# A change to a kernel

A Trainium2 kernel in Tile for eight cores. Each change is traced through the code before it is run; then its result is given, and at the end why.

## The kernel

This version passes the check below. Lines that stand in the diff are not repeated here, as marked.

~~~python
from concourse import mybir
import concourse.bass as bass
BF = mybir.dt.bfloat16
F32 = mybir.dt.float32
ALU = mybir.AluOpType
ACT = mybir.ActivationFunctionType
AX = mybir.AxisListType
LN_EPS = 1e-5
# ... lines 9 to 14 stand in the diff
    nc = tc.nc
    x = ins["x"]
    out = outs[0]
# ... lines 18 to 76 stand in the diff
        V.tensor_copy(cmat32[:], cmat[:])
        b16 = cp.tile([128, 8, 16], BF, name="b16")
        G.affine_select(out=b16[:], in_=ones[:].rearrange("p (a b) -> p a b", a=8), compare_op=ALU.is_ge, fill=0.0,
                        base=0, pattern=[[-16, 8], [0, 16]], channel_multiplier=1)
        G.affine_select(out=b16[:], in_=b16[:], compare_op=ALU.is_ge, fill=0.0,
                        base=15, pattern=[[16, 8], [0, 16]], channel_multiplier=-1)
        parm = cp.tile([128, 2], F32, name="parm")
        for p in range(2):
            V.reduce_sum(parm[:, p:p + 1], b16[:, p::2, 0], axis=AX.X)
        id64 = cp.tile([128, 64], BF, name="id64")
        V.tensor_add(id64[:], ident[:, 0:64], ident[:, 64:128])
        halfo = cp.tile([128, 2, 65], BF, name="halfo")
        V.memset(halfo[:], 0.0)
        V.memset(halfo[0:64, 0, :], 1.0)
        V.memset(halfo[64:128, 1, :], 1.0)
        oexp = cp.tile([65, 2, 2, 16], BF, name="oexp")
# ... lines 93 to 175 stand in the diff
        for w in range(NW):
            c_ = cp.tile([128, 3, 9], BF, name=f"cnt{w}")
            V.memset(c_[:, :, 8:9], 1.0)
            cnt.append(c_)
# ... lines 180 to 206 stand in the diff
            S.activation(rstd[:], rstd[:], ACT.Exp, scale=-0.5)
# ... lines 208 to 232 stand in the diff
                S.copy(vex[w][:, p, :, :, p, :], vp[:, :, :, p, :])
            if w == 0:
# ... lines 235 to 287 stand in the diff
                             start=p == 0, stop=p == 1, tile_position=(0, 32 * r), skip_group_check=True)
            for i in range(NI):
                for p in range(2):
                    for r in range(4):
# ... lines 292 to 318 stand in the diff
            tt = [(slice(0, NP, 2), 128), (slice(1, NP, 2), 128)]
# ... lines 320 to 348 stand in the diff
            ind = wp.tile([128, nt, 2], F32, name="ind")
            V.tensor_tensor(ind[:, :, 0], lgs[:, :, 0], lgs[:, :, 1], ALU.is_ge)
            V.tensor_tensor(ind[:, :, 1], lgs[:, :, 1], lgs[:, :, 0], ALU.is_gt)
            m1 = wp.tile([128, nt, 2], F32, name="m1")
            V.tensor_reduce(m1[:], ev, axis=AX.X, op=ALU.max)
# ... lines 354 to 411 stand in the diff
            cc.wait_inc(recv, 16, acquire=[every[:]])
        ov = out.rearrange("(r b) s c -> r b s c", r=8)
        for w in range(NW):
            for i in range(NI):
                b = w * NI + i
                (nc.sync if b % 2 else S).dma_start(
                    out=ov[:, b, 1:65, :].rearrange("r (p e) c -> p r (e c)", e=2),
                    in_=every[32 * i:32 * i + 32, :, 2 * w:2 * w + 2, :].rearrange("p r a c -> p r (a c)"))
        nc.sync.dma_start(out=ov[:, :, 0, :].rearrange("r b c -> b r c"), in_=every[0:8, :, 4, :])
~~~

## The check

Each version is built for the chip and then run in the instruction-level simulator with its race detector on. The run must end, and the outputs must be finite and agree with the reference within bounds. A version can fail by a data race, a semaphore race, a deadlock, NaN or inf, wrong values, a read of memory that it has not written, or a refusal by the build. The simulator fills memory that was never written with NaN and refuses most reads of bytes that still belong to an earlier tile. Tile gives a tile its slot at its first write; tiles of one tag take their slots in the order in which the code first writes them, while other ready work may be reordered; a deadlock over slots is found when the kernel is built.

## Change 1, to the kernel above

~~~diff
--- before.py
+++ after.py
@@ -9,6 +9,9 @@
 NI = 4
 NW = 2
 SEQ = 65
+L = NI * SEQ
+NP = NI * 64
+H = NI // 2
 def input_shard_spec():
     return {"x": (("core_a", "core_b", "hbm"), None, None, None)}
 def kernel(tc, ins, outs):
@@ -18,59 +21,70 @@
     V, S, G, T = nc.vector, nc.scalar, nc.gpsimd, nc.tensor
     with tc.sbuf_pool(name="const", bufs=1) as cp, \
             tc.sbuf_pool(name="work", bufs=2) as wp, \
-            tc.psum_pool(name="ptok", bufs=1) as ptok, \
             tc.psum_pool(name="pbig", bufs=2) as pbig, \
-            tc.psum_pool(name="psml", bufs=2) as psml:
-        W = cp.tile([128, 128 * 56], BF, name="W")
-        S.dma_start(out=W[:, :2352], in_=ins["L0_tok_W"][:, :])
-        xt = [cp.tile([128, NI // 2, 3584], BF, name=f"xt{w}") for w in range(NW)]
-        k = 0
-        for w in range(NW):
+            tc.psum_pool(name="psml", bufs=4) as psml:
+        def big(name):
+            return pbig.tile([128, 2, 512], F32, name=name, tag="big")
+        def sml(shape, dt, name):
+            return psml.tile(shape, dt, name=name, tag="m")
+        W = cp.tile([128, 106 * 56], BF, name="W")
+        nc.sync.dma_start(out=W[:, :2352], in_=ins["L0_tok_W"][:, :])
+        xt = [[cp.tile([128, H, 3584], BF, name=f"xt{w}{hf}") for hf in range(2)] for w in range(NW)]
+        def load_x(w, engs):
+            k = 0
             for i in range(NI):
-                hf, j = divmod(i, NI // 2)
+                hf, j = divmod(i, H)
                 for c in range(3):
-                    eng = nc.sync if k % 3 else S
+                    eng = engs[k % len(engs)]
                     k += 1
                     eng.dma_start(
-                        out=xt[w][64 * hf + 14 * c:64 * hf + 14 * (c + 1), j, :].rearrange("p (a b) -> p a b", a=8),
+                        out=xt[w][hf][64 * hf + 14 * c:64 * hf + 14 * (c + 1), j, :].rearrange("p (a b) -> p a b", a=8),
                         in_=x[w * NI + i, c].rearrange("(a p e) w -> p a (e w)", a=8, e=2))
-        V.memset(W[:, 2352:3584], 0.0)
-        V.memset(W[:, 3584 + 2352:], 0.0)
-        V.tensor_copy(W[:, 3584:3584 + 2352], W[:, 0:2352])
+        load_x(0, [S, nc.sync])
+        load_x(1, [nc.sync])
         ident = cp.tile([128, 128], BF, name="ident")
         G.memset(ident[:], 0.0)
         G.affine_select(out=ident[:], in_=ident[:], compare_op=ALU.not_equal, fill=1.0, base=0,
                         pattern=[[-1, 128]], channel_multiplier=1)
+        ones = cp.tile([128, 128], BF, name="ones")
+        V.memset(ones[:], 1.0)
+        wz = cp.tile([128, 512], BF, name="wz")
+        V.memset(wz[:], 0.0)
+        V.memset(W[:, 2352:3584], 0.0)
         vec = cp.tile([32, 128], BF, name="vec")
-        G.memset(vec[:], 0.0)
+        V.memset(vec[:], 0.0)
+        wu = big("wu")
+        for k in range(10):
+            T.matmul(wu[:, k % 2, :], lhsT=ones[:], rhs=wz[:], start=True, stop=True)
+        pe = cp.tile([65, 128], BF, name="pe")
+        G.dma_start(out=pe[:], in_=ins["L0_tok_pos_embed"][:, :])
         rows = ["L0_tok_b", None, "L0_attn_bq", "L0_attn_bk", "L0_attn_bv", "L0_attn_bo", "L0_ffn_ln_scale", "L0_ffn_ln_bias"]
         for r, n in enumerate(rows):
             src = ins["L0_tok_class_token"][:, :] if n is None else ins[n][:].unsqueeze(0)
             G.dma_start(out=vec[r:r + 1, :], in_=src)
-        G.dma_start(out=vec[8:10, :], in_=ins["L0_ffn_group_gate_w"][:, :])
-        G.dma_start(out=vec[10:18, :], in_=ins["L0_ffn_expert_gate_w"][:, :])
-        pe = cp.tile([65, 128], BF, name="pe")
-        G.dma_start(out=pe[:], in_=ins["L0_tok_pos_embed"][:, :])
         wqkvo = cp.tile([128, 4, 128], BF, name="wqkvo")
         for r, n in enumerate(["L0_attn_Wq", "L0_attn_Wk", "L0_attn_Wv", "L0_attn_Wo"]):
             G.dma_start(out=wqkvo[:, r, :], in_=ins[n][:, :])
+        G.dma_start(out=vec[8:10, :], in_=ins["L0_ffn_group_gate_w"][:, :])
+        G.dma_start(out=vec[10:18, :], in_=ins["L0_ffn_expert_gate_w"][:, :])
         grow = cp.tile([1, 10], BF, name="grow")
         G.dma_start(out=grow[:, 0:2], in_=ins["L0_ffn_group_bias"][:].unsqueeze(0))
         G.dma_start(out=grow[:, 2:10], in_=ins["L0_ffn_expert_bias"][:].unsqueeze(0))
         win = cp.tile([128, 2, 4, 128], BF, name="win")
-        G.dma_start(out=win[:, 0], in_=ins["L0_ffn_shared_in_w"].rearrange("(a p) c -> p a c", p=128))
-        G.dma_start(out=win[:, 1], in_=ins["L0_ffn_expert_in_w"].rearrange("(a p) c -> p a c", p=128))
+        nc.sync.dma_start(out=win[:, 1], in_=ins["L0_ffn_expert_in_w"].rearrange("(a p) c -> p a c", p=128))
+        nc.sync.dma_start(out=win[:, 0], in_=ins["L0_ffn_shared_in_w"].rearrange("(a p) c -> p a c", p=128))
+        wex = cp.tile([128, 8, 256], BF, name="wex")
+        nc.sync.dma_start(out=wex[:], in_=ins["L0_ffn_expert_out_weight"].rearrange("e c k -> c e k"))
         wso = cp.tile([128, 256], BF, name="wso")
-        G.dma_start(out=wso[:], in_=ins["L0_ffn_shared_out_w"][:, :])
-        wex = cp.tile([128, 8, 256], BF, name="wex")
-        G.dma_start(out=wex[:], in_=ins["L0_ffn_expert_out_weight"].rearrange("e c k -> c e k"))
+        nc.sync.dma_start(out=wso[:], in_=ins["L0_ffn_shared_out_w"][:, :])
         eb = cp.tile([9, 128], BF, name="eb")
         G.dma_start(out=eb[0:8, :], in_=ins["L0_ffn_expert_out_bias"][:, :])
         G.dma_start(out=eb[8:9, :], in_=ins["L0_ffn_shared_out_b"][:].unsqueeze(0))
-        ones = cp.tile([128, 128], BF, name="ones")
-        V.memset(ones[:], 1.0)
+        S.preload_act_table_set("natural_log_exp_and_others")
         onem = cp.tile([128, 128], BF, name="onem")
         V.memset(onem[:], 1.0 / 128)
+        onem32 = cp.tile([128, 128], F32, name="onem32")
+        V.memset(onem32[:], 1.0 / 128)
         cmat = cp.tile([128, 128], BF, name="cmat")
         V.tensor_sub(cmat[:], ident[:], onem[:])
         cmat32 = cp.tile([128, 128], F32, name="cmat32")
@@ -93,83 +107,21 @@
         V.memset(oexp[:], 0.0)
         for p in range(2):
             V.memset(oexp[:, p, p, :], 1.0)
-        lt = cp.tile([128, 4, 4], F32, name="lt")
-        G.affine_select(out=lt[:], in_=ones[:, 0:16].rearrange("p (a b) -> p a b", a=4), compare_op=ALU.is_gt,
+        thr = cp.tile([128, 4, 4], F32, name="thr")
+        V.memset(thr[:], -1e-37)
+        G.affine_select(out=thr[:], in_=thr[:], compare_op=ALU.is_gt,
                         fill=0.0, base=0, pattern=[[1, 4], [-1, 4]], channel_multiplier=0)
-        S.preload_act_table_set("natural_log_exp_and_others")
         epsc = cp.tile([128, 3], F32, name="epsc")
-        V.memset(epsc[:, 2:3], 1e-6)
         V.memset(epsc[:, 0:1], LN_EPS)
         V.memset(epsc[:, 1:2], LN_EPS * LN_EPS / (1.0 + LN_EPS))
-        WT = cp.tile([128, 56, 128], BF, name="WT")
-        Wv = W[:].rearrange("p (m s) -> p m s", s=56)
-        for g in range(7):
-            pt = pbig.tile([128, 8, 128], BF, name="pt", tag="big")
-            for u in range(8):
-                s = g * 8 + u
-                T.transpose(pt[:, u, :], Wv[:, :, s], ident[:])
-            if g % 2:
-                V.tensor_copy(WT[:, g * 8:(g + 1) * 8, :], pt[:])
-            else:
-                S.copy(WT[:, g * 8:(g + 1) * 8, :], pt[:])
-        pv = psml.tile([128, 96], BF, name="pv", tag="m")
-        T.transpose(pv[:, 0:32], vec[:, :], ident[0:32, 0:32])
-        colf = cp.tile([128, 32], F32, name="colf")
-        V.tensor_copy(colf[:], pv[:, 0:32])
-        gT = cp.tile([128, 10], BF, name="gT")
-        V.tensor_copy(gT[:], pv[:, 8:18])
-        gT32 = cp.tile([128, 10], F32, name="gT32")
-        lbb = cp.tile([128, 1], BF, name="lbb")
-        V.tensor_copy(lbb[:], colf[:, 7:8])
-        bo2 = cp.tile([128, 1], F32, name="bo2")
-        ls2 = cp.tile([128, 1], F32, name="ls2")
-        V.tensor_scalar_mul(ls2[:], colf[:, 6:7], (1.0 + LN_EPS) ** -0.5)
-        V.tensor_scalar_mul(gT32[:], colf[:, 8:18], ls2[:])
-        pg = psml.tile([1, 10], F32, name="pg", tag="m")
-        T.matmul(pg[:], lhsT=lbb[:], rhs=gT[:], start=True, stop=True)
-        grow32 = cp.tile([1, 10], F32, name="grow32")
-        V.tensor_add(grow32[:], pg[:], grow[:])
+        V.memset(epsc[:, 2:3], 1e-6)
         ones32 = cp.tile([1, 128], F32, name="ones32")
         V.memset(ones32[:], 1.0)
-        pv2 = psml.tile([128, 66], BF, name="pv2", tag="m")
-        T.transpose(pv2[:, 0:65], pe[:, :], ident[0:65, 0:65])
-        peT = cp.tile([128, 65], BF, name="peT")
-        V.tensor_copy(peT[:], pv2[:, 0:65])
-        ccol = cp.tile([128, 1], F32, name="ccol")
-        V.tensor_mul(ccol[:], colf[:, 1:2], peT[:, 0:1])
-        wT = cp.tile([128, 4, 128], BF, name="wT")
-        pt = pbig.tile([128, 8, 128], BF, name="pt", tag="big")
-        for r in range(4):
-            T.transpose(pt[:, r, :], wqkvo[:, r, :], ident[:])
-        V.tensor_copy(wT[:], pt[:, 0:4, :])
-        bvb = cp.tile([128, 1], BF, name="bvb")
-        V.tensor_copy(bvb[:], colf[:, 4:5])
-        pb = psml.tile([128, 1], F32, name="pb", tag="m")
-        T.matmul(pb[:], lhsT=wT[:, 3, :], rhs=bvb[:], start=True, stop=True)
-        V.tensor_add(bo2[:], pb[:], colf[:, 5:6])
-        winT = cp.tile([128, 8, 128], BF, name="winT")
-        pt = pbig.tile([128, 8, 128], BF, name="pt", tag="big")
-        for r in range(8):
-            T.transpose(pt[:, r, :], win[:, r // 4, r % 4, :], ident[:])
-        S.copy(winT[:], pt[:])
-        soT = cp.tile([128, 2, 128], BF, name="soT")
-        pt = pbig.tile([128, 8, 128], BF, name="pt", tag="big")
-        for r in range(2):
-            T.transpose(pt[:, r, :], wso[:, r * 128:(r + 1) * 128], ident[:])
-        S.copy(soT[:], pt[:, 0:2, :])
-        exT = cp.tile([128, 2, 8, 128], BF, name="exT")
-        for kc in range(2):
-            pt = pbig.tile([128, 8, 128], BF, name="pt", tag="big")
-            for e in range(8):
-                T.transpose(pt[:, e, :], wex[:, e, kc * 128:(kc + 1) * 128], ident[:])
-            S.copy(exT[:, kc], pt[:])
-        hT = [cp.tile([128, NI, SEQ], F32, name=f"hT{w}") for w in range(NW)]
-        for w in range(NW):
-            V.tensor_copy(hT[w][:, :, 0], ccol[:].broadcast_to([128, NI]))
         vex = [cp.tile([65, 2, NI, 4, 2, 16], BF, name=f"vex{w}") for w in range(NW)]
         for w in range(NW):
             G.memset(vex[w][:], 0.0)
-        NP = NI * 64
+        hT = [cp.tile([128, NI, SEQ], F32, name=f"hT{w}") for w in range(NW)]
+        hb = [cp.tile([128, NI, SEQ], BF, name=f"hb{w}") for w in range(NW)]
         h2 = [cp.tile([128, NP + (NI * NW if w == NW - 1 else 0)], F32, name=f"h2{w}") for w in range(NW)]
         qcm = cp.tile([128, 8], BF, name="qcm")
         cnt = []
@@ -180,27 +132,76 @@
         mine = cp.tile([128, 5, 128], BF, name="mine")
         V.memset(mine[:, 4, :], 0.0)
         every = cp.tile([128, 8, 5, 128], BF, name="every")
-        for w in range(NW):
-            L = NI * SEQ
-            last = w == NW - 1
-            H = NI // 2
-            tps = []
-            for hf in range(2):
-                tps.append(ptok.tile([128, H, 64], F32, name=f"tok{hf}"))
-            xv = [xt[w][64 * hf:64 * hf + 42].rearrange("p i (a e x j) -> p i a e x j", a=8, e=2, x=8) for hf in range(2)]
+        V.tensor_copy(W[:, 3584:3584 + 1400], W[:, 0:1400])
+        S.copy(W[:, 3584 + 1400:3584 + 2352], W[:, 1400:2352])
+        WT = cp.tile([128, 56, 128], BF, name="WT")
+        Wv = W[:].rearrange("p (m s) -> p m s", s=56)
+        for g in range(7):
+            pt = sml([128, 8, 128], BF, "pt")
+            for u in range(8):
+                T.transpose(pt[0:106, u, :], Wv[:, :, g * 8 + u], ident[:])
+            if g % 2:
+                S.copy(WT[0:106, g * 8:(g + 1) * 8, :], pt[0:106])
+            else:
+                V.tensor_copy(WT[0:106, g * 8:(g + 1) * 8, :], pt[0:106])
+        def tokens_mm(w):
+            tps = [sml([128, H, 64], F32, f"tok{hf}") for hf in range(2)]
+            xv = [xt[w][hf][64 * hf:64 * hf + 42].rearrange("p i (a e x j) -> p i a e x j", a=8, e=2, x=8) for hf in range(2)]
             for s in range(56):
                 for hf in range(2):
                     T.matmul(tps[hf][:].rearrange("p i (a x) -> p i a x", a=8), lhsT=WT[64 * hf:64 * hf + 42, s, :],
                              rhs=xv[hf][:, :, :, s // 28, :, s % 28], start=s == 0, stop=s == 55)
-            for hf in range(2):
-                V.scalar_tensor_tensor(out=hT[w][:, hf * H:(hf + 1) * H, 1:65], in0=tps[hf][:], scalar=colf[:, 0:1],
-                                       in1=peT[:, 1:65].unsqueeze(1).broadcast_to([128, H, 64]), op0=ALU.add, op1=ALU.mult)
-            hflat = hT[w][:].rearrange("p i s -> p (i s)")
-            hc = psml.tile([128, L], F32, name="hc", tag="m")
-            T.matmul(hc[:], lhsT=cmat32[:], rhs=hflat, start=True, stop=True)
+            return tps
+        def tokens_out(w, tps):
+            for dst in (hb[w], hT[w]):
+                for hf in range(2):
+                    V.scalar_tensor_tensor(out=dst[:, hf * H:(hf + 1) * H, 1:65], in0=tps[hf][:], scalar=colf[:, 0:1],
+                                           in1=peT[:, 1:65].unsqueeze(1).broadcast_to([128, H, 64]), op0=ALU.add, op1=ALU.mult)
+        tps0 = tokens_mm(0)
+        pv = sml([128, 96], BF, "pv")
+        T.transpose(pv[:, 0:32], vec[:, :], ident[0:32, 0:32])
+        colf = cp.tile([128, 32], F32, name="colf")
+        V.tensor_copy(colf[:], pv[:, 0:32])
+        gT = cp.tile([128, 10], BF, name="gT")
+        V.tensor_copy(gT[:], pv[:, 8:18])
+        pv2 = sml([128, 66], BF, "pv2")
+        T.transpose(pv2[:, 0:65], pe[:, :], ident[0:65, 0:65])
+        peT = cp.tile([128, 65], BF, name="peT")
+        V.tensor_copy(peT[:], pv2[:, 0:65])
+        ccol = cp.tile([128, 1], F32, name="ccol")
+        V.tensor_mul(ccol[:], colf[:, 1:2], peT[:, 0:1])
+        for w in range(NW):
+            V.tensor_copy(hT[w][:, :, 0], ccol[:].broadcast_to([128, NI]))
+            V.tensor_copy(hb[w][:, :, 0], ccol[:].broadcast_to([128, NI]))
+        wT = cp.tile([128, 4, 128], BF, name="wT")
+        pt = sml([128, 4, 128], BF, "ptq")
+        for r in range(4):
+            T.transpose(pt[:, r, :], wqkvo[:, r, :], ident[:])
+        S.copy(wT[:], pt[:, 0:4, :])
+        bvb = cp.tile([128, 2], BF, name="bvb")
+        V.tensor_copy(bvb[:, 0:1], colf[:, 4:5])
+        V.tensor_copy(bvb[:, 1:2], colf[:, 7:8])
+        bo2 = cp.tile([128, 1], F32, name="bo2")
+        pb = sml([128, 16], F32, "pb")
+        T.matmul(pb[:, 0:1], lhsT=wT[:, 3, :], rhs=bvb[:, 0:1], start=True, stop=True)
+        V.tensor_add(bo2[:], pb[:, 0:1], colf[:, 5:6])
+        ls2 = cp.tile([128, 1], F32, name="ls2")
+        V.tensor_scalar_mul(ls2[:], colf[:, 6:7], (1.0 + LN_EPS) ** -0.5)
+        gT32 = cp.tile([128, 10], F32, name="gT32")
+        V.tensor_scalar_mul(gT32[:], colf[:, 8:18], ls2[:])
+        pg = sml([1, 10], F32, "pg")
+        T.matmul(pg[:], lhsT=bvb[:, 1:2], rhs=gT[:], start=True, stop=True)
+        grow32 = cp.tile([1, 10], F32, name="grow32")
+        V.tensor_add(grow32[:], pg[:], grow[:])
+        tokens_out(0, tps0)
+        def attention(w):
+            last = w == NW - 1
+            hbf = hb[w][:].rearrange("p i s -> p (i s)")
+            hc = sml([128, L], F32, "hc")
+            T.matmul(hc[:], lhsT=cmat[:], rhs=hbf, start=True, stop=True)
             sq = wp.tile([128, L], BF, name="sq")
             S.square(sq[:], hc[:])
-            va = psml.tile([128, L], F32, name="va", tag="m")
+            va = sml([128, L], F32, "va")
             T.matmul(va[:], lhsT=onem[:], rhs=sq[:], start=True, stop=True)
             rstd = wp.tile([128, L], F32, name="rstd")
             S.activation(rstd[:], va[:], ACT.Ln, bias=epsc[:, 0:1])
@@ -208,25 +209,30 @@
             xn = wp.tile([128, NI, SEQ], BF, name="xn")
             xnf = xn[:].rearrange("p i s -> p (i s)")
             V.tensor_mul(xnf, hc[:], rstd[:])
-            kp = psml.tile([128, L], F32, name="kp", tag="m")
+            kp = sml([128, L], F32, "kp")
             T.matmul(kp[:], lhsT=wT[:, 1, :], rhs=xnf, start=True, stop=True)
-            kr = wp.tile([128, L], BF, name="kr")
-            V.tensor_scalar(kr[:], kp[:], colf[:, 3:4], 0.0, op0=ALU.add, op1=ALU.max)
-            qp = psml.tile([128, L], F32, name="qp", tag="m")
+            kr = wp.tile([128, NI, SEQ], BF, name="kr")
+            krf = kr[:].rearrange("p i s -> p (i s)")
+            V.tensor_scalar(krf, kp[:], colf[:, 3:4], 0.0, op0=ALU.add, op1=ALU.max)
+            qp = sml([128, L], F32, "qp")
             T.matmul(qp[:], lhsT=wT[:, 0, :], rhs=xnf, start=True, stop=True)
             qr = wp.tile([128, L], BF, name="qr")
             S.activation(qr[:], qp[:], ACT.Relu, bias=colf[:, 2:3])
-            ks = psml.tile([128, L], F32, name="ks", tag="m")
-            T.matmul(ks[:], lhsT=b16[:].rearrange("p a b -> p (a b)"), rhs=kr[:], start=True, stop=True)
+            ks = sml([128, L], F32, "ks")
+            T.matmul(ks[:], lhsT=b16[:].rearrange("p a b -> p (a b)"), rhs=krf, start=True, stop=True)
             rk = wp.tile([128, L], F32, name="rk")
             S.activation(rk[:], ks[:], ACT.Ln, bias=epsc[:, 2:3])
             S.activation(rk[:], rk[:], ACT.Exp, scale=-1.0)
             kx = wp.tile([128, 2, NI, SEQ], BF, name="kx")
             for p in range(2):
-                V.tensor_scalar_mul(kx[:, p].rearrange("p i s -> p (i s)"), kr[:], parm[:, p:p + 1])
+                V.tensor_scalar_mul(kx[:, p].rearrange("p i s -> p (i s)"), krf, parm[:, p:p + 1])
             q = wp.tile([128, NI, SEQ], BF, name="q")
-            V.tensor_mul(q[:].rearrange("p i s -> p (i s)"), qr[:], rk[:])
-            vp = psml.tile([65, NI, 4, 2, 16], F32, name="vp", tag="m")
+            qf = q[:].rearrange("p i s -> p (i s)")
+            V.tensor_mul(qf, qr[:], rk[:])
+            qx = wp.tile([128, NI, 2, 64], BF, name="qx")
+            for p in range(2):
+                V.tensor_scalar_mul(qx[:, :, p, :], q[:, :, 1:65], parm[:, p:p + 1])
+            vp = sml([65, NI, 4, 2, 16], F32, "vp")
             for i in range(NI):
                 T.matmul(vp[:, i].rearrange("p r a d -> p (r a d)"), lhsT=xn[:, i, :], rhs=wT[:, 2, :], start=True, stop=True)
             for p in range(2):
@@ -235,53 +241,50 @@
                 V.tensor_mul(qcm[:], b16[:, :, 0], q[:, 0, 0:1].broadcast_to([128, 8]))
             npair = NI // 2
             ngm = wp.tile([128, 4, npair, 2], BF, name="ngm")
+            dg = [wp.tile([128, 2, npair, 2, 64], BF, name=f"dg{r2}") for r2 in range(2)]
             for r2 in range(2):
-                s1 = pbig.tile([128, 2, 512], F32, name="s1", tag="big")
-                for rr in range(2):
-                    r = 2 * r2 + rr
-                    for i in range(NI):
-                        pr, hf = divmod(i, 2)
+                s1 = big("s1")
+                for i in range(NI):
+                    pr, hf = divmod(i, 2)
+                    for rr in range(2):
+                        r = 2 * r2 + rr
                         T.matmul(s1[64 * hf:64 * hf + 64, rr, pr * 130:(pr + 1) * 130].rearrange("q (a s) -> q a s", a=2),
                                  lhsT=q[32 * r:32 * r + 32, i, 1:65], rhs=kx[32 * r:32 * r + 32, :, i, :], start=True, stop=True)
                 V.tensor_reduce(ngm[:, 2 * r2:2 * r2 + 2].rearrange("q r b a -> q r (b a)"),
                                 s1[:, :, 0:npair * 130].rearrange("q r (c s) -> q r c s", s=65),
                                 axis=AX.X, op=ALU.max, negate=True)
-            c1 = psml.tile([8, NI, SEQ], F32, name="c1", tag="m")
-            for p in range(2):
-                T.matmul(c1[:].rearrange("h i s -> h (i s)"), lhsT=qcm[:], rhs=kx[:, p].rearrange("p i s -> p (i s)"),
-                         start=p == 0, stop=p == 1)
+                for pr in range(npair):
+                    V.tensor_mul(dg[r2][:, :, pr],
+                                 id64[:].unsqueeze(1).unsqueeze(1).broadcast_to([128, 2, 2, 64]),
+                                 ngm[:, 2 * r2:2 * r2 + 2, pr, :].unsqueeze(3).broadcast_to([128, 2, 2, 64]))
+            c1 = sml([8, NI, SEQ], F32, "c1")
+            T.matmul(c1[:].rearrange("h i s -> h (i s)"), lhsT=qcm[:], rhs=krf, start=True, stop=True)
             ngc = wp.tile([8, NI], F32, name="ngc")
             V.tensor_reduce(ngc[:], c1[:], axis=AX.X, op=ALU.max, negate=True)
             dgc = wp.tile([8, NI, 8], BF, name="dgc")
             V.tensor_mul(dgc[:], ident[0:8, 0:8].unsqueeze(1).broadcast_to([8, NI, 8]), ngc[:].unsqueeze(2).broadcast_to([8, NI, 8]))
-            dg = wp.tile([128, 4, npair, 2, 64], BF, name="dg")
-            for pr in range(npair):
-                V.tensor_mul(dg[:, :, pr].rearrange("q r a s -> q (r a) s") if False else dg[:, :, pr],
-                             id64[:].unsqueeze(1).unsqueeze(1).broadcast_to([128, 4, 2, 64]),
-                             ngm[:, :, pr, :].unsqueeze(3).broadcast_to([128, 4, 2, 64]))
             P = wp.tile([65, 4, 2, NI, SEQ], BF, name="P")
             for r2 in range(2):
-                st = pbig.tile([128, 2, 512], F32, name="st", tag="big")
+                st = big("st")
+                stv = [st[0:65, rr, :].rearrange("s (i a q) -> s i a q", a=2, i=NI) for rr in range(2)]
+                for i in range(NI):
+                    for rr in range(2):
+                        r = 2 * r2 + rr
+                        T.matmul(stv[rr][:, i], lhsT=kr[32 * r:32 * r + 32, i, :], rhs=qx[32 * r:32 * r + 32, i],
+                                 start=i == 0, stop=False, skip_group_check=True)
                 for rr in range(2):
-                    r = 2 * r2 + rr
-                    stv = st[0:65, rr, 0:2 * NI * 64].rearrange("s (a i q) -> s a i q", a=2, i=NI)
-                    for i in range(NI):
-                        for p in range(2):
-                            T.matmul(stv[:, p, i, :], lhsT=kx[32 * r:32 * r + 32, p, i, :], rhs=q[32 * r:32 * r + 32, i, 1:65],
-                                     start=i == 0 and p == 0, stop=False, skip_group_check=True)
                     for i in range(NI):
                         pr, hf = divmod(i, 2)
-                        T.matmul(stv[:, :, i, :], lhsT=halfo[:, hf, :], rhs=dg[:, r, pr], start=False, stop=True, skip_group_check=True)
-                for rr in range(2):
-                    S.activation(P[:, 2 * r2 + rr, :, :, 1:65], st[0:65, rr, 0:2 * NI * 64].rearrange("s (a i q) -> s a i q", a=2, i=NI), ACT.Exp)
-            sc = psml.tile([65, NI, 8], F32, name="sc", tag="m")
+                        T.matmul(stv[rr][:, i], lhsT=halfo[:, hf, :], rhs=dg[r2][:, rr, pr], start=False, stop=i == NI - 1,
+                                 skip_group_check=True)
+                    S.activation(P[:, 2 * r2 + rr, :, :, 1:65], stv[rr].rearrange("s i a q -> s a i q"), ACT.Exp)
+            sc = sml([65, NI, 8], F32, "sc")
             for i in range(NI):
-                for p in range(2):
-                    T.matmul(sc[:, i, :], lhsT=kx[:, p, i, :], rhs=qcm[:], start=p == 0, stop=False, skip_group_check=True)
+                T.matmul(sc[:, i, :], lhsT=kr[:, i, :], rhs=qcm[:], start=True, stop=False, skip_group_check=True)
                 T.matmul(sc[:, i, :], lhsT=ones[0:8, 0:65], rhs=dgc[:, i, :], start=False, stop=True, skip_group_check=True)
             S.activation(P[:, :, :, :, 0].rearrange("s r a i -> s (r a) i"), sc[:].rearrange("s i h -> s h i"), ACT.Exp)
-            den = psml.tile([128, NI, SEQ], F32, name="den", tag="m")
-            av = psml.tile([128, NI, SEQ], F32, name="av", tag="m")
+            den = sml([128, NI, SEQ], F32, "den")
+            av = sml([128, NI, SEQ], F32, "av")
             for p in range(2):
                 for r in range(4):
                     T.matmul(den[32 * r:32 * r + 32], lhsT=oexp[:, p].rearrange("s a d -> s (a d)"), rhs=P[:, r, p],
@@ -292,27 +295,33 @@
                         T.matmul(av[32 * r:32 * r + 32, i, :], lhsT=vex[w][:, p, i, r].rearrange("s a d -> s (a d)"), rhs=P[:, r, p, i, :],
                                  start=p == 0, stop=p == 1, tile_position=(0, 32 * r), skip_group_check=True)
             rd = wp.tile([128, L], F32, name="rd")
-            V.reciprocal(rd[:], den[:].rearrange("p i s -> p (i s)"))
+            S.activation(rd[:], den[:].rearrange("p i s -> p (i s)"), ACT.Ln)
+            S.activation(rd[:], rd[:], ACT.Exp, scale=-1.0)
             at = wp.tile([128, NI, SEQ], BF, name="at")
-            V.tensor_mul(at[:].rearrange("p i s -> p (i s)"), av[:].rearrange("p i s -> p (i s)"), rd[:])
-            op = psml.tile([128, NI, SEQ], F32, name="op", tag="m")
-            T.matmul(op[:].rearrange("p i s -> p (i s)"), lhsT=wT[:, 3, :], rhs=at[:].rearrange("p i s -> p (i s)"), start=True, stop=True)
-            hc_ = h2[NW - 1][:, NP + w * NI:NP + (w + 1) * NI]
-            V.scalar_tensor_tensor(out=hc_, in0=op[:, :, 0], scalar=bo2[:], in1=hT[w][:, :, 0], op0=ALU.add, op1=ALU.add)
+            atf = at[:].rearrange("p i s -> p (i s)")
+            V.tensor_mul(atf, av[:].rearrange("p i s -> p (i s)"), rd[:])
+            op = sml([128, NI, SEQ], F32, "op")
+            T.matmul(op[:].rearrange("p i s -> p (i s)"), lhsT=wT[:, 3, :], rhs=atf, start=True, stop=True)
             V.scalar_tensor_tensor(out=h2[w][:, 0:NP].rearrange("p (i s) -> p i s", i=NI), in0=op[:, :, 1:65], scalar=bo2[:],
                                    in1=hT[w][:, :, 1:65], op0=ALU.add, op1=ALU.add)
+            V.scalar_tensor_tensor(out=h2[NW - 1][:, NP + w * NI:NP + (w + 1) * NI], in0=op[:, :, 0], scalar=bo2[:],
+                                   in1=hT[w][:, :, 0], op0=ALU.add, op1=ALU.add)
+        def ffn(w):
+            last = w == NW - 1
             M = NP + (NI * NW if last else 0)
-            hc2 = psml.tile([128, M], F32, name="hc2", tag="m")
+            hc2 = sml([128, M], F32, "hc2")
             T.matmul(hc2[:], lhsT=cmat32[:], rhs=h2[w][:], start=True, stop=True)
-            sq2 = wp.tile([128, M], BF, name="sq2")
+            sq2 = wp.tile([128, M], F32, name="sq2")
             S.square(sq2[:], hc2[:])
-            va2 = psml.tile([128, M], F32, name="va2", tag="m")
-            T.matmul(va2[:], lhsT=onem[:], rhs=sq2[:], start=True, stop=True)
+            va2 = sml([128, M], F32, "va2")
+            T.matmul(va2[:], lhsT=onem32[:], rhs=sq2[:], start=True, stop=True)
             h2b = wp.tile([128, M], BF, name="h2b")
             G.tensor_copy(h2b[:], h2[w][:])
             rs2 = wp.tile([128, M], F32, name="rs2")
             S.activation(rs2[:], va2[:], ACT.Ln, bias=epsc[:, 1:2])
             S.activation(rs2[:], rs2[:], ACT.Exp, scale=-0.5)
+            if last:
+                S.preload_act_table_set("exp_and_others")
             V.tensor_mul(rs2[:], hc2[:], rs2[:])
             fl = wp.tile([128, M], BF, name="fl")
             V.tensor_scalar(fl[:], rs2[:], ls2[:], colf[:, 7:8], op0=ALU.mult, op1=ALU.add)
@@ -320,29 +329,39 @@
             if last:
                 tt.append((slice(NP, M), NI * NW))
             nt = len(tt)
-            lg = psml.tile([128, 3, 10], F32, name="lg", tag="m")
+            lg = sml([128, 3, 10], F32, "lg")
             if last:
                 V.memset(lg[:, 2, :], 0.0)
-            for t, (sl, m) in enumerate(tt):
-                T.matmul(lg[0:m, t, :], lhsT=rs2[:, sl], rhs=gT32[:], start=True, stop=False, skip_group_check=True)
-                T.matmul(lg[0:m, t, :], lhsT=ones32[0:1, 0:m], rhs=grow32[:], start=False, stop=True, skip_group_check=True)
-            gg = []
-            for u in range(2):
-                a = pbig.tile([128, 2, 512], F32, name="a", tag="big")
-                b = pbig.tile([128, 2, 512], F32, name="b", tag="big")
+            gg = [None, None]
+            def swiglu(u):
+                b = big("b")
+                a = big("a")
                 for j in range(2):
                     T.matmul(a[:, j, 0:M], lhsT=winT[:, 4 * u + j, :], rhs=fl[:], start=True, stop=True)
                 for j in range(2):
                     T.matmul(b[:, j, 0:M], lhsT=winT[:, 4 * u + 2 + j, :], rhs=fl[:], start=True, stop=True)
                 th = wp.tile([128, 2, M], F32, name="th")
-                S.activation(th[:], a[:, :, 0:M], ACT.Exp, scale=-1.0)
-                V.tensor_scalar_add(th[:], th[:], 1.0)
-                V.reciprocal(th[:], th[:])
-                u_ = wp.tile([128, 2, M], BF, name="u_")
-                V.tensor_mul(u_[:], th[:], a[:, :, 0:M])
+                sg = wp.tile([128, 2, M], BF, name="sg")
+                ab = wp.tile([128, 2, M], BF, name="ab")
                 g_ = wp.tile([128, 2, M], BF, name=f"g{u}")
-                V.tensor_mul(g_[:], u_[:], b[:, :, 0:M])
-                gg.append(g_)
+                bs = wp.tile([128, 2, M], BF, name="bs")
+                S.copy(bs[:], b[:, :, 0:M])
+                if last:
+                    S.activation(sg[:], a[:, :, 0:M], ACT.Tanh, scale=0.5)
+                    V.tensor_mul(ab[:], a[:, :, 0:M], bs[:])
+                    V.scalar_tensor_tensor(out=g_[:], in0=sg[:], scalar=1.0, in1=ab[:], op0=ALU.add, op1=ALU.mult)
+                else:
+                    S.activation(th[:], a[:, :, 0:M], ACT.Exp, scale=-1.0)
+                    V.tensor_mul(ab[:], a[:, :, 0:M], bs[:])
+                    V.tensor_scalar(th[:], th[:], 1.0, 1e18, op0=ALU.add, op1=ALU.min)
+                    S.activation(th[:], th[:], ACT.Ln, scale=0.5)
+                    S.activation(sg[:], th[:], ACT.Exp, scale=-1.0)
+                    V.tensor_mul(g_[:], sg[:], ab[:])
+                gg[u] = g_
+            for t, (sl, m) in enumerate(tt):
+                T.matmul(lg[0:m, t, :], lhsT=rs2[:, sl], rhs=gT32[:], start=True, stop=False, skip_group_check=True)
+                T.matmul(lg[0:m, t, :], lhsT=ones32[0:1, 0:m], rhs=grow32[:], start=False, stop=True, skip_group_check=True)
+            swiglu(1)
             lgs = wp.tile([128, nt, 10], F32, name="lgs")
             V.tensor_copy(lgs[:], lg[:, 0:nt, :])
             ev = lgs[:, :, 2:10].rearrange("p t (g e) -> p t g e", g=2)
@@ -354,58 +373,89 @@
             ex = wp.tile([128, nt, 2, 4], F32, name="ex")
             V.tensor_sub(ex[:], ev, m1[:].unsqueeze(3).broadcast_to([128, nt, 2, 4]))
             S.activation(ex[:], ex[:], ACT.Exp)
-            evf = lgs[:, :, 2:10].rearrange("p t (g e) -> p t g e", g=2)
             rank = wp.tile([128, nt * 2, 4], F32, name="rank")
             gm = wp.tile([128, nt * 2, 4, 4], F32, name="gm")
-            gm2 = wp.tile([128, nt * 2, 4, 4], F32, name="gm2")
             ec = wp.tile([128, nt * 2, 4], F32, name="ec")
-            V.tensor_copy(ec[:].rearrange("p (t g) e -> p t g e", g=2), evf)
+            G.tensor_copy(ec[:].rearrange("p (t g) e -> p t g e", g=2), ev)
             ej = ec[:].unsqueeze(2).broadcast_to([128, nt * 2, 4, 4])
             ei = ec[:].unsqueeze(3).broadcast_to([128, nt * 2, 4, 4])
-            V.tensor_tensor(gm[:], ej, ei, ALU.is_gt)
-            V.tensor_tensor(gm2[:], ej, ei, ALU.is_equal)
-            V.tensor_mul(gm2[:], gm2[:], lt[:].unsqueeze(1).broadcast_to([128, nt * 2, 4, 4]))
-            V.tensor_add(gm[:], gm[:], gm2[:])
+            G.tensor_sub(gm[:], ej, ei)
+            G.tensor_tensor(gm[:], gm[:], thr[:].unsqueeze(1).broadcast_to([128, nt * 2, 4, 4]), ALU.is_gt)
             V.tensor_reduce(rank[:], gm[:], axis=AX.X, op=ALU.add)
             cw = cnt[w]
             indb = ind[:].unsqueeze(3).broadcast_to([128, nt, 2, 4])
+            rk4 = rank[:].rearrange("p (t g) e -> p t g e", g=2)
             cwv = cw[:, 0:nt, 0:8].rearrange("p t (g e) -> p t g e", g=2)
-            V.scalar_tensor_tensor(out=cwv, in0=rank[:].rearrange("p (t g) e -> p t g e", g=2), scalar=2.0, in1=indb,
-                                   op0=ALU.is_lt, op1=ALU.mult)
-            exi = wp.tile([128, nt, 2, 4], F32, name="exi")
-            V.tensor_mul(exi[:], ex[:], indb)
-            wsel = wp.tile([128, nt, 2, 4], F32, name="wsel")
-            V.tensor_mul(wsel[:], ex[:], cwv)
-            z = wp.tile([128, nt], F32, name="z")
-            V.tensor_reduce(z[:], exi[:].rearrange("p t g e -> p t (g e)"), axis=AX.X, op=ALU.add)
+            V.scalar_tensor_tensor(out=cwv, in0=rk4, scalar=2.0, in1=indb, op0=ALU.is_lt, op1=ALU.mult)
+            wz2 = wp.tile([128, 2, nt, 2, 4], F32, name="wz2")
+            V.tensor_mul(wz2[:, 0], ex[:], indb)
+            V.tensor_mul(wz2[:, 1], ex[:], cwv)
+            zd = wp.tile([128, 2, nt], F32, name="zd")
+            V.tensor_reduce(zd[:].rearrange("p k t -> p (k t)"), wz2[:].rearrange("p k t g e -> p (k t) (g e)"), axis=AX.X, op=ALU.add)
             d = wp.tile([128, nt], F32, name="d")
-            V.tensor_reduce(d[:], wsel[:].rearrange("p t g e -> p t (g e)"), axis=AX.X, op=ALU.add)
-            V.scalar_tensor_tensor(out=d[:], in0=z[:], scalar=1e-8, in1=d[:], op0=ALU.mult, op1=ALU.add)
+            V.scalar_tensor_tensor(out=d[:], in0=zd[:, 0], scalar=1e-8, in1=zd[:, 1], op0=ALU.mult, op1=ALU.add)
             V.reciprocal(d[:], d[:])
             comb = wp.tile([128, nt, 8], F32, name="comb")
-            V.tensor_mul(comb[:], wsel[:].rearrange("p t g e -> p t (g e)"), d[:].unsqueeze(2).broadcast_to([128, nt, 8]))
+            V.tensor_mul(comb[:], wz2[:, 1].rearrange("p t g e -> p t (g e)"), d[:].unsqueeze(2).broadcast_to([128, nt, 8]))
             cT = wp.tile([9, 3, 128], BF, name="cT")
-            pc = psml.tile([9, 3, 128], BF, name="pc", tag="m")
+            pc = sml([9, 3, 128], BF, "pc")
             for t, (sl, m) in enumerate(tt):
                 T.transpose(pc[:, t, 0:m], cw[0:m, t, :], ident[0:m, 0:m])
-                S.copy(cT[:, t, 0:m], pc[:, t, 0:m])
+            V.tensor_copy(cT[:, 0:2, :], pc[:, 0:2, :])
+            if last:
+                V.tensor_copy(cT[:, 2, 0:NI * NW], pc[:, 2, 0:NI * NW])
+            prs = []
             for t, (sl, m) in enumerate(tt):
-                y = pbig.tile([128, 8, 128], F32, name="y", tag="big")
+                y = big("y").rearrange("p a (e c) -> p (a e) c", e=4)
                 for e4 in range(2):
                     for kc in range(2):
                         T.matmul(y[0:m, 4 * e4:4 * e4 + 4, :], lhsT=gg[1][:, kc, sl], rhs=exT[:, kc, 4 * e4:4 * e4 + 4, :],
                                  start=kc == 0, stop=kc == 1)
-                pr_ = wp.tile([128, 8, 128], BF, name="pr_")
-                V.tensor_mul(pr_[0:m], y[0:m], comb[0:m, t, :].unsqueeze(2).broadcast_to([m, 8, 128]))
-                f = psml.tile([128, 128], F32, name="f", tag="m")
+                pr_ = wp.tile([128, 8, 128], BF, name=f"pr{t}")
+                ne = 5
+                V.tensor_mul(pr_[0:m, 0:ne], y[0:m, 0:ne], comb[0:m, t, 0:ne].unsqueeze(2).broadcast_to([m, ne, 128]))
+                for e in range(ne, 8):
+                    S.mul(pr_[0:m, e, :], y[0:m, e, :], comb[0:m, t, e:e + 1])
+                prs.append(pr_)
+                if t == 0:
+                    swiglu(0)
+            for t, (sl, m) in enumerate(tt):
+                f = sml([128, 128], F32, "f")
                 T.matmul(f[0:m], lhsT=h2b[:, sl], rhs=ident[:], start=True, stop=False)
+                T.matmul(f[0:m], lhsT=cT[:, t, 0:m], rhs=eb[:], start=False, stop=False)
                 for kc in range(2):
                     T.matmul(f[0:m], lhsT=gg[0][:, kc, sl], rhs=soT[:, kc, :], start=False, stop=False)
-                T.matmul(f[0:m], lhsT=cT[:, t, 0:m], rhs=eb[:], start=False, stop=False)
                 for e in range(8):
-                    T.matmul(f[0:m], lhsT=ident[0:m, 0:m], rhs=pr_[0:m, e, :], start=False, stop=e == 7)
+                    T.matmul(f[0:m], lhsT=ident[0:m, 0:m], rhs=prs[t][0:m, e, :], start=False, stop=e == 7)
                 dst = mine[0:m, 4, :] if t == 2 else mine[:, 2 * w + t, :]
-                S.copy(dst, f[0:m])
+                if t % 2:
+                    V.tensor_copy(dst, f[0:m])
+                else:
+                    S.copy(dst, f[0:m])
+        attention(0)
+        tps1 = tokens_mm(1)
+        tokens_out(1, tps1)
+        winT = cp.tile([128, 8, 128], BF, name="winT")
+        pt = sml([128, 8, 128], BF, "pt")
+        for r in range(8):
+            T.transpose(pt[:, r, :], win[:, r // 4, r % 4, :], ident[:])
+        for u in range(2):
+            S.copy(winT[:, 4 * u:4 * u + 2], pt[:, 4 * u:4 * u + 2])
+            S.mul(winT[:, 4 * u + 2:4 * u + 4], pt[:, 4 * u + 2:4 * u + 4], 0.5)
+        soT = cp.tile([128, 2, 128], BF, name="soT")
+        exT = cp.tile([128, 2, 8, 128], BF, name="exT")
+        for kc in range(2):
+            pt = sml([128, 8, 128], BF, "pt")
+            for e in range(8):
+                T.transpose(pt[:, e, :], wex[:, e, kc * 128:(kc + 1) * 128], ident[:])
+            S.copy(exT[:, kc], pt[:])
+        pt = sml([128, 8, 128], BF, "pt")
+        for r in range(2):
+            T.transpose(pt[:, r, :], wso[:, r * 128:(r + 1) * 128], ident[:])
+        S.copy(soT[:], pt[:, 0:2, :])
+        attention(1)
+        ffn(0)
+        ffn(1)
         with tc.collective(replica_groups=[list(range(8))], shared_outs=[every[:]], sems=1) as cc:
             (recv,) = cc.sems
             cc.remote_dma_broadcast_einops(every[:], mine[:], remote_sem=recv, repeat="R p a f -> S p R a f")
~~~

### Trace

1. The hunks in order.
 - Constants L=260, NP=256, H=2 move to module level.
 - Pools: `ptok` goes, `psml` gets 4 buffers (tag "m"), `pbig` keeps 2 (tag "big").
 - W shrinks to 106*56; `xt` becomes four tiles; DMA engines change; `wz`, `wu`, `onem32` are new.
 - `lt` becomes `thr`; `hb` is new; the W copy splits over two engines; WT uses 106 partitions.
 - Tokens, attention and FFN become functions. Attention uses `kr`/`qx` for the second score product and splits `dg`.
 - FFN: tanh or Ln/Exp SwiGLU, GpSimd ranking, `wz2`/`zd`, `y` evacuated by two engines, `winT` second halves scaled by 0.5.

2. PSUM space. A "big" tile is 2*512*4 = 4096 bytes, two banks; two slots take four. Every `sml` tile is at most 2048 bytes ([128,8,128] BF is exactly 2048), so four slots take four banks. The total is 8 of 8.

3. SBUF space. Const tiles with 32-byte padding: W 11872, `xt` 57344, WT 14336, `every` 10240, the rest about 32 KB, in all about 125.9 KB. Work tiles: attention about 14.8 KB, FFN about 18.7 KB, times two buffers about 67 KB. About 193 KB stands against the roughly 208 KiB that the Trainium skill's SBUF page gives as usable. It fits by some 20 KB.

4. W coverage. The DMA fills 0:2352, a memset 2352:3584, VectorE 3584:4984, ScalarE 4984:5936, and 106*56 = 5936. Each transpose reads [128,106] and writes `pt[0:106, u, :]`. The token matmul reads WT rows 0:42 and 64:106, all written. The four `xt` tiles are loaded on rows 64*hf..64*hf+41, exactly what `xv` reads. No unwritten byte is read.

5. Do moved DMAs cast on a hardware queue? `win`, `wex`, `wso` move from GpSimd to sync and land in BF. In the passing code `L0_tok_W` and `x` already load into BF tiles on S and sync without a cast. The DRAM dtypes of the moved three are not printed; a differing one would be refused, but nothing printed says they differ.

6. Slots of tag "m". `tokens_mm(0)` holds two slots until `tokens_out(0, tps0)`, which needs `colf` and `peT`. Between, `pv`, `pv2`, `ptq`, `pb`, `pg` use the two others, each read by an instruction that waits on nothing later: `ptq` gets `pv`'s slot after `colf` and `gT` are copied. In attention `hc`, `va` are free once `xn` is made; `den` and `av` are live together and `op` takes a third slot. In the FFN `lg` goes at `lgs`, then `pc`, then `f`. `tokens_out(1)` follows directly after `tokens_mm(1)`. No cycle.

7. Slots of tag "big". `wu` is released after its tenth matmul. `s1` twice, then `st` twice: `st` for r2=0 needs the first `s1` read by the reduce, which waits on nothing of `st`. In the FFN the order of first writes is a, b, y0, a, b, y1 (then y2). y0 needs `gg[1]`, made from the first a and b, which are then free. The second a and b read only `winT` and `fl`. `gg[0]` is read only in the later `f` loop. No cycle.

8. Row tiles in `s1` and `st`. The loop now alternates rr inside i. For r2=0, i=0: row tile 0 writes bank 0, row tile 32 writes bank 1; i=3 the same. The PSUM page forbids different row tiles in one bank at once; each K=32 tile keeps its own bank here. The two token chains at rows 0 and 64 also have separate tiles, hence banks.

9. Accumulation in `st`. At i=0 `start=True` clears the bits of the 2 KiB bank on three quadrants. i=1..3 use other columns with bits clear, so they overwrite. The `halfo` products then add `-max`: sum over p of halfo[p,hf]*id64[p,q]*ngm gives ngm[64*hf+q]. `dg[r2][:, rr, pr]` is [128,2,64], matching `stv[rr][:, i]`. Masking q by `parm` in place of k gives the same head product, since `parm` is 0 or 1. In `sc` each i finishes its pair before the next `start=True`. `c1` over `krf` equals the old sum over both masks.

10. Reciprocal by Ln and Exp on `den`: with the maximum subtracted, a term near 1 is in each sum, so the logarithm is of a positive number. Finite.

11. Layer norm in BF. `cmat` holds 127/128 and -1/128, exact in bf16. `hb` is written by `tokens_out` for columns 1:65 and by the `ccol` copy for column 0, both before `attention`. The residual still takes F32 `hT`. The added rounding is of the size of that already in `xn`. Routing could in principle flip on near ties, but `va2` becomes F32, in the safer direction.

12. SwiGLU. `winT` rows 4u+2, 4u+3 carry 0.5, so `bs` is b/2. Last wave: (tanh(a/2)+1)*a*b/2 equals a*sigmoid(a)*b. First wave: exp(-ln((1+e^-a)/2)) = 2*sigmoid(a), times a*b/2. Both agree. In the last wave `th` is created but never written; a slot is given at first write, so it takes none.

13. Tables. `exp_and_others` is preloaded after the last wave's Ln, while wave 0 still has Ln work that may drift past it. The ScalarE page says a load is put before each activation that needs one, so drift costs time. The set has exp and tanh.

14. Ranking. `thr[i,j]` is -1e-37 where i>j, else 0. e_j-e_i > thr counts ties of earlier j and strict wins otherwise, as before. -1e-37 is a normal fp32 number. All GpSimd operands (`ec`, `gm`, `thr`, `lgs`) are in SBUF, three free dims. Whether is_gt is allowed there for a two-tensor instruction, the Trainium skill does not say.

15. `y` bank conflict? VectorE reads experts 0..4, so bank 0 and expert 4 of bank 1; ScalarE reads 5..7 of bank 1. The PSUM page counts simultaneous reads by two engines as a collision. The two instructions are on one tile, and Tile serialises any two engines on one bank within a tensor. Ordered. `big("y").rearrange` is called on the tile without `[:]`, unlike elsewhere, and `S.mul` takes a [m,1] operand. The merge (a e) is contiguous (512 = 4*128), and a per-partition scale is legal on ScalarE. Whether the tile object has that method is not printed.

16. `cT`: columns 0:2 are copied whole after transposes with m=128, and column 2 only 0:8 with m=8. The `f` product reads `cT[:, t, 0:m]`. `wz2` and `zd` are written whole before being read. `mine` and the collective keep their shape, and `mine[:, 4, :]` still has its memset.

17. Weighing. No step found a certain fault. The remaining doubt is of the builder (steps 5, 14, 15) and of rounding at routing ties (step 11). The riskiest new access is the shared read of `y`'s second bank, closed by Tile's same-bank ordering. The forecast is that the version passes.

Verdict before the run: it passes the check (chance of passing: 80 in 100).

### Result

The version was refused by the build.

~~~text
AssertionError: tensor_tensor on nc.gpsimd: is_gt with in0 dt.float32, in1 dt.float32 and out dt.float32 has no Pool-engine datapath: with a floating-point out the Pool engine runs only pow, or add, subtract and mult on floating-point inputs (neuron-cc: NCC_IBIR766 "the Pool engine only supports pow/add/subtract/mult for float TensorTensor", or NCC_IXCG966 / NCC_IXCG083 when in0 is a 32- or 64-bit integer); use nc.vector.tensor_tensor
~~~

## Trying a fix

The message names `tensor_tensor` on `nc.gpsimd` with `is_gt`, both inputs float32 and the output float32. With a floating-point output, `tensor_tensor` on the Pool engine has only pow, or add, subtract and mult on floating-point inputs. The line is `G.tensor_tensor(gm[:], gm[:], thr[:]...broadcast_to(...), ALU.is_gt)`: `gm` and `thr` are F32 tiles, and `G` is `nc.gpsimd`. Before the change the comparisons ran on `V`; the change moved this one to `G`. Step 14 raised the question and left it open. A repair can run the comparison on an engine that has it. VectorE does, as the build accepts the `is_ge` and `is_gt` that make `ind` earlier in `ffn`. The printed `G.tensor_sub` is a float subtract and `G.tensor_copy` is another instruction, so both stay on GpSimd, and the `thr` form of the ranking stays.

~~~diff
--- before.py
+++ after.py
@@ -381,5 +381,5 @@
             ei = ec[:].unsqueeze(3).broadcast_to([128, nt * 2, 4, 4])
             G.tensor_sub(gm[:], ej, ei)
-            G.tensor_tensor(gm[:], gm[:], thr[:].unsqueeze(1).broadcast_to([128, nt * 2, 4, 4]), ALU.is_gt)
+            V.tensor_tensor(gm[:], gm[:], thr[:].unsqueeze(1).broadcast_to([128, nt * 2, 4, 4]), ALU.is_gt)
             V.tensor_reduce(rank[:], gm[:], axis=AX.X, op=ALU.add)
             cw = cnt[w]
~~~

The comparison keeps its operands, shape and threshold, and both inputs start at partition 0. Tile orders the GpSimd subtraction before it and the reduce after it; no tile or slot is added. The refusal came before the lines below it in `ffn` were built, so `big("y").rearrange` on a tile, `S.mul` with a per-partition operand, and rounding at routing ties remain untested. These doubts are the main weight against a pass. Chance of passing: 70 in 100.

The patched version passed the check.

The run confirms that the comparison's engine was the only obstacle under this check; `big("y").rearrange`, `S.mul` and the changed rounding passed with it. The patched version was not run on a chip. The patch cures the fault for the check. It gives up one part of the change, the comparison on GpSimd.

## Why change 1 failed

The deciding rule comes from the build's message: on the Pool engine it is the operation together with the dtypes that decides, so a float subtract between two tensors is allowed where a float comparison is not. The values in `thr` play no part.

Before the change these lines were protected because both comparisons of the ranking, the is_gt into `gm` and the is_equal into `gm2`, ran on VectorE.

On a chip. The build refuses this version, so no program exists and nothing reaches a chip.

The trace in hindsight. Step 14 reached the right line and asked the right question: whether is_gt is allowed on GpSimd "for a two-tensor instruction". It left the question open. Step 17 then listed it only as a doubt of the builder and named the shared read of `y` as the riskiest access. Step 14's checks of the ranking's logic, the memory, the number of free dims and the normal range of -1e-37 have no bearing on whether the engine has the operation.

The printed code gave cause for more weight. The two-tensor comparisons beside it, `V.tensor_tensor(ind[:, :, 0], lgs[:, :, 0], lgs[:, :, 1], ALU.is_ge)` and its is_gt twin, are on VectorE, and so were the removed ones. The GpSimd comparisons printed in the passing kernel are `affine_select` calls, a different instruction and so no evidence for `tensor_tensor`.

The other doubts, the DMA dtypes of step 5, the rounding at routing ties of step 11 and `big("y").rearrange` with `S.mul` of step 15, stand unchanged in the patched version and so were no faults under this check. Step 11 is loose where it says that `va2` becomes F32: that tile was F32 before, and what became F32 is the operands of its matmul, `sq2` and `onem32`.

To carry over. When a change moves a `tensor_tensor` from VectorE to GpSimd, check its operation against its dtypes: by this build's message a floating-point output there allows only pow, or add, subtract and mult on floating-point inputs, so a comparison with a floating-point output is refused.
